# A change to a kernel

A Trainium2 kernel in raw Bass. Each change is traced through the code before it is run; then its result is given, and at the end why.

## The inputs

From the reference program:

~~~python
kernel_name = 'mk_flamingo_gated_d2_seqx_r4_2a418d'
~~~

The reference program's inputs, by name, type and shape:

~~~text
x: float32 [8, 100, 256]
ctx_768: float32 [8, 361, 192]
mask_BxS2_bk0: bool [8, 361]
g_xattn: float32 [2]
g_ffn: float32 [2]
L0_xattn_Wq: float32 [256, 512]
L0_xattn_Wk: float32 [192, 512]
L0_xattn_Wv: float32 [192, 512]
L0_xattn_Wo: float32 [512, 256]
L0_xattn_bo: float32 [256]
L0_ffn_wf: float32 [256, 256]
L0_ffn_uf: float32 [256, 256]
L0_ffn_bf: float32 [256]
L0_ffn_wi: float32 [256, 256]
L0_ffn_ui: float32 [256, 256]
L0_ffn_bi: float32 [256]
L0_ffn_wc: float32 [256, 256]
L0_ffn_uc: float32 [256, 256]
L0_ffn_bc: float32 [256]
L0_ffn_wo: float32 [256, 256]
L0_ffn_uo: float32 [256, 256]
L0_ffn_bo: float32 [256]
L0_ffn_in_c: float32 [256]
L1_xattn_ln_x_g: float32 [192]
L1_xattn_ln_x_b: float32 [192]
L1_xattn_ln_l_g: float32 [256]
L1_xattn_ln_l_b: float32 [256]
L1_xattn_qn_g: float32 [64]
L1_xattn_kn_g: float32 [64]
L1_xattn_Wq: float32 [256, 256]
L1_xattn_Wkv: float32 [512, 192]
L1_xattn_Wlkv: float32 [512, 256]
L1_xattn_Wo: float32 [256, 256]
L1_xattn_bo: float32 [256]
L1_ffn_router_w: float32 [32, 256]
L1_ffn_router_bias: float32 [32]
L1_ffn_gate_w: float32 [32, 128, 256]
L1_ffn_up_w: float32 [32, 128, 256]
L1_ffn_down_w: float32 [32, 256, 128]
L1_ffn_sgate_w: float32 [512, 256]
L1_ffn_sup_w: float32 [512, 256]
L1_ffn_sdown_w: float32 [256, 512]
~~~

## The kernel

This version passes the check below. Parts that the changes do not touch are left out, as marked.

~~~python
import concourse.bass as bass
from concourse import mybir
from contextlib import ExitStack
NB = 8
S = 100
D = 256
KD = D // 128
C = 192
CR = C - 128
L = 361
LT = 3
LP = LT * 128
LR = L - 2 * 128
H0 = 8
H1 = 4
DH = 64
I0 = H0 * DH
I1 = H1 * DH
NK1 = LP + S
NE = 32
NSH = 4
TOK = NB * S
HALF = TOK // 2
BIG = 1e30
# ... lines 25 to 27 left out
        self.at, self.kind, self.count, self.high = {}, {}, {}, {}
# ... lines 29 to 31 left out
        for n, (key, kind) in enumerate(seq):
# ... lines 33 to 40 left out
    def bank(self, key):
        return self.banks[self.at[key] % len(self.banks)]
    def done(self, key):
        return self.at[key] + 1
    def emptied(self, key):
        return self.count[key]
# ... lines 47 to 49 left out
def build(nc, x, ctx, ctx_t, mask, rows, gate_rows, cols, w0, wo0, wffn, wlat, wctx, wo1, wrt, wmoe, ident_in, sel_in, out):
    F = mybir.dt.float32
    R = mybir.dt.float32r
    BF = mybir.dt.bfloat16
# ... lines 54 to 56 left out
    LE = L + 1
    with ExitStack() as stack, ExitStack() as early, ExitStack() as mid, ExitStack() as late:
        def sb(name, shape, dt=F, where=stack):
            return where.enter_context(nc.sbuf_tensor(name, shape, dt))
        def sem(name):
# ... lines 62 to 73 stand in the diff
        unit = sb("unit", [128, 1])
        nhalf = sb("nhalf", [128, 16])
        X = sb("X", [S, NB, D])
        xnfull = sb("XN", [128, NB * D])
        XN = xnfull[0:S, :].rearrange("p (b n) -> p b n", b=NB)
        WH = sb("WH", [128, 8 * KD * D], R)
        WL = sb("WL", [128, 8 * KD * D], R)
        Wrt = sb("Wrt", [128, KD, NE])
        P = sb("P", [S, 3, 512])
        PTs = sb("PTs", [128, 2, 4 * S])
        osb = sb("osb", [S, 2, I0])
        oTh = sb("oTh", [128, 2, 4, S], R)
        oTl = sb("oTl", [128, 2, 4, S], R)
        bn = sb("bn", [S, 6])
        bnc = sb("bnc", [128, LT, 6])
        MV = sb("MV", [128, 4, NB, 2])
        RS = sb("RS", [128, 4, NB])
# ... lines 91 to 100 left out
        bob = sb("bob", [S, 3, D])
        lmax = sb("lmax", [S, NB])
        lsum = sb("lsum", [S, NB])
        lrec = sb("lrec", [S, NB])
        def halves(t, lo, hi, k):
            return t[:, lo:hi].rearrange("p (k n) -> p k n", k=k)
        WF = [t[:, :].rearrange("p (g k n) -> p g k n", g=8, k=KD) for t in (WH, WL)]
# ... lines 108 to 128 stand in the diff
        v1flat = V1[:, :, :, :].rearrange("p b t n -> p (b t n)")
        ctok = xnfull[:, 0:2 * LT * C].rearrange("p (s t n) -> p s t n", s=2, t=LT)
        cval = xnfull[:, 2 * LT * C:2 * LT * C + 2 * LP].rearrange("p (k n) -> p k n", k=2)
        cells = [sb(n, [128, KD, S], R, mid) for n in ("cellH", "cellL")]
        mask8 = sb("mask8", [1, NB, L], mybir.dt.uint8, mid)
# ... lines 134 to 144 left out
        after = mid
# ... lines 146 to 166 left out
        w3b = take(v1flat, NB * 3 * NE // 2, S).bitcast(BF).rearrange("p (b n) -> p b n", b=NB)
        wT3 = take(v1flat, TOK // 2, 96).bitcast(BF)
# ... lines 169 to 181 stand in the diff
                 "st1", "rs1", "xn1", "j2", "e2a", "e2v", "h2",
                 "gated", "sigd", "tand", "celld", "cell_hi", "cell_lo",
                 "cst", "crs", "cnd", "cvald", "cnh", "cnl", "ksqd", "kss", "knd", "wctx_split", "lat_hi", "lat_lo",
                 "st2", "rs2", "z2d", "zh", "zl", "j3", "e3a", "e3v", "h3", "qss", "qknd",
                 "st3", "rs3", "y4", "j4", "e4v", "lsub", "lexp", "w3r",
# ... lines 187 to 210 stand in the diff
            if t + 1 < NB:
                seq += [(("ct", t + 1, i), "dve") for i in range(LT)]
            if t > 0:
                seq += [(("kt", t - 1, i), "dve") for i in range(LT)]
        J2 = Jobs([bank[0], bank[1], bank[6], bank[7]], seq)
# ... lines 216 to 218 left out
        seq = []
# ... lines 220 to 225 left out
        HEADS0 = NB * H0
        SBANK = [bank[2], bank[3], bank[6]]
        block = stack.enter_context(nc.Block())
        @block.sync
        def _(sp):
            def load_ct(b):
                s = b % 2
                if b >= 2:
                    sp.wait_ge(ct_split, 2 * (b - 1))
                sp.dma_start(cT[:, s, :, :], ctx_t[:, b, :].rearrange("(k p) n -> p k n", p=128)).then_inc(ld_ct[s], 16)
            def load_ck(b):
                s = b % 2
# ... lines 238 to 263 stand in the diff
                load_ck(b)
            sp.wait_ge(j2, len(J2.left))
            sp.wait_ge(cell_lo, NB + 1)
            sp.dma_start(rawlat[:, 0:6 * D].rearrange("p (k n) -> p k n", k=KD), wlat.rearrange("(k p) n -> p k n", p=128)).then_inc(ld_lat, 16)
            sp.dma_start(rawlat[:, 6 * D:8 * D].rearrange("p (k n) -> p k n", k=KD), wo1.rearrange("(k p) n -> p k n", p=128)).then_inc(ld_lat, 16)
            sp.wait_ge(pvd, HEADS0 + NB * H1)
# ... lines 270 to 284 left out
        def _(pool):
            chain = [0]
            def own(ins):
                chain[0] += 1
                ins.then_inc(plink, 1)
                pool.wait_ge(plink, chain[0])
            def split(dst, src, done):
                own(pool.tensor_copy(dst[0], src))
# ... lines 293 to 341 stand in the diff
            split([Wctx[i][:, :, :] for i in range(2)], ctxraw[:, :, :], wctx_split)
            pool.wait_ge(ld_mask, 16)
            own(pool.memset(maskb[:, :, 0:LP], -BIG))
            own(pool.memset(maskb[:, :, LP:NK1], 0.0))
            pool.tensor_scalar(maskb[:, :, 0:L], mask8[:, :, :], BIG, -BIG, ALU.mult, ALU.add).then_inc(init, 1)
            def context_scale(b):
                s = b % 2
                pool.wait_ge(cst, b + 1)
                power(rstdc[:, s, :], mvc[:, s, :, 1], LT).then_inc(crs, 1)
# ... lines 351 to 403 left out
        def _(pe):
            def empty(jobs, key, ev):
                before = jobs.before(key)
                if before:
                    pe.wait_ge(ev[before[0]], before[1])
            def emptied(jobs, key, ev):
                eng, n = jobs.emptied(key)
                pe.wait_ge(ev[eng], n)
# ... lines 412 to 414 left out
            def product(dst, w, v, start, stop, skip=False):
                pe.matmul(dst, w[0], v[0], start=start, stop=False, skip_group_check=skip)
                pe.matmul(dst, w[0], v[1], start=False, stop=False, skip_group_check=skip)
                return pe.matmul(dst, w[1], v[0], start=False, stop=stop, skip_group_check=skip)
# ... lines 419 to 447 left out
            def heads(n, g0, sc, pv, tiles):
# ... lines 449 to 454 left out
                pv(n - 1)
            def turn_rows(jobs, key, sem_out, src, n):
# ... lines 457 to 547 stand in the diff
                for i in range(LT):
                    key = ("ct", b, i)
# ... lines 550 to 552 left out
                    m.then_inc(j2, 1)
# ... lines 554 to 587 left out
            def gates_c(t):
                pe.wait_ge(cell_hi, t + 1)
                for low in range(2):
                    if low:
                        pe.wait_ge(cell_lo, t + 1)
                    for g in range(3):
                        for m in range(KD):
                            for k in range(KD):
# ... lines 596 to 599 left out
                                else:
                                    for half in w:
                                        pe.matmul(gate_out(t, g, m), half, cells[0][:, k, :], start=False, stop=False,
# ... lines 603 to 610 stand in the diff
                gates_c(t)
# ... lines 612 to 619 left out
            pe.wait_ge(e2v, J2.total["dve"])
# ... lines 621 to 627 stand in the diff
                    key = ("hx", b)
                    empty(J3, key, E3)
                    dst = J3.bank(key)[0:S, 0:D]
# ... lines 631 to 646 left out
                def sc(h):
                    o = 64 * (h % 2)
                    score(HEADS0 + r * H1 + h, qT1[o:o + 64, r, h // 2, :], kT1[o:o + 64, r, h // 2, :], NK1, maskb[0:1, r, :])
                def pv(h):
                    values(HEADS0 + r * H1 + h, h, NB + r, lambda i, k: V1[0:k, r, i, h * DH:(h + 1) * DH], [128, 128, 128, S])
# ... lines 652 to 760 left out
        def _(act):
            def job(sem_in, jobs, key):
# ... lines 763 to 769 stand in the diff
                if g >= 3:
                    act.wait_ge(ptd, g - 2)
                act.activation(P[:, g % 3, 0:nk], SBANK[g % 3][0:S, 0:nk], ACT.Exp, bias=nmax[:, g:g + 1],
                               accum_out=esum[:, g:g + 1]).then_inc(expd, 1)
            def turned(g, tiles):
                act.wait_ge(ptd, g + 1)
                if g >= 2:
                    act.wait_ge(pvd, g - 1)
                copy(PTs[:, g % 2, 0:tiles * S], bank[4 + g % 2][:, 0:tiles * S]).then_inc(pt_a, 1)
            def heads(n, g0, nk, tiles):
                for h in range(n):
                    if (g0 + h) % 2 == 0:
                        turned(g0 + h, tiles)
                    if h + 3 < n:
# ... lines 784 to 818 stand in the diff
                    act.wait_ge(j2, J2.done(("kv", b - 1, LT - 1)))
                copy(cnT[0][:, :, :], cval).then_inc(cnh, 1)
# ... lines 821 to 916 left out
        def _(dve):
            chain = [0]
            def own(ins):
                chain[0] += 1
                ins.then_inc(link, 1)
                dve.wait_ge(link, chain[0])
            def job(sem_in, jobs, key):
                dve.wait_ge(sem_in, jobs.done(key))
            def stats(src, p, b, done):
# ... lines 926 to 930 left out
                dve.tensor_scalar(mv[:, 1:2], mv[:, 1:2], 1e-5, None, ALU.add).then_inc(done, 1)
            def standardise(b, p):
                return dve.tensor_scalar(XN[:, b, :], X[:, b, :], MV[0:S, p, b, 0:1], RS[0:S, p, b:b + 1], ALU.subtract, ALU.mult)
            def low(jobs, key, hsem, dst, src, hi):
                dve.wait_ge(hsem, jobs.high[key])
# ... lines 936 to 960 stand in the diff
                dve.wait_ge(scored, g + 1)
                dve.tensor_reduce(nmax[:, g:g + 1], SBANK[g % 3][0:S, 0:nk], AX.X, ALU.max, negate=True).then_inc(maxed, 1)
            def turned(g, tiles):
                dve.wait_ge(ptd, g + 1)
                dve.wait_ge(pvd, g - 1) if g >= 2 else None
                dve.tensor_copy(PTs[:, g % 2, 0:tiles * S], bank[4 + g % 2][:, 0:tiles * S]).then_inc(pt_v, 1)
            def heads(n, g0, nk, tiles):
                for h in range(n):
                    if (g0 + h) % 2:
                        turned(g0 + h, tiles)
                    if h + 3 < n:
                        maximum(g0 + h + 3, nk)
            def normalise(bt, g0, n):
# ... lines 974 to 980 left out
            def output(jobs, j, h, e, b, gain, n):
                s = b % 2
                key = ("ot", b)
                src = chunks(jobs.bank(key)[:, 0:n * S], n)
                low(jobs, key, h, oTl[:, s, 0:n, :], src, oTh[:, s, 0:n, :]).then_inc(e, 1)
                key = ("wo", b)
                job(j, jobs, key)
# ... lines 988 to 1028 stand in the diff
                dve.tensor_copy(cells[0][:, :, :], cell[:, t % 2, :, :]).then_inc(cell_hi, 1)
                dve.wait_ge(cell_hi, t + 1)
                dve.tensor_tensor(cells[1][:, :, :], cell[:, t % 2, :, :], cells[0][:, :, :].bitcast(F), ALU.subtract).then_inc(cell_lo, 1)
# ... lines 1032 to 1071 left out
            def key_turn(b):
                for i in range(LT):
                    key = ("kt", b, i)
                    job(j2, J2, key)
                    dve.tensor_copy(kT1[:, b, :, i * 128:(i + 1) * 128], chunks(J2.bank(key)[:, 0:D], KD)).then_inc(e2v, 1)
            dve.wait_ge(j1, len(J1.left))
# ... lines 1078 to 1088 stand in the diff
            context_stats(1)
# ... lines 1090 to 1114 left out
            for r in ROUNDS:
# ... lines 1116 to 1162 left out
                if real(r + 2):
# ... lines 1164 to 1166 left out
                    dve.tensor_scalar(ssq[:, b, :], ssq[:, b, :], 1.0 / DH, 1e-16, ALU.mult, ALU.max).then_inc(qss, 1)
                if real(r):
                    heads(H1, HEADS0 + r * H1, NK1, 4)
                    normalise(NB + r, HEADS0 + r * H1, H1)
# ... lines 1171 to 1177 stand in the diff
            def router_2():
                dve.wait_ge(lexp, 1)
# ... lines 1180 to 1255 left out
    def chunks(w):
        return w.reshape(-1, KD, 128, 128).transpose(0, 2, 1, 3).reshape(-1, 128, D)
# ... lines 1258 to 1293 left out
~~~

## The check

Each version is built for the chip and then run in the instruction-level simulator with its race detector on. The run must end, and the outputs must be finite and agree with the reference within bounds. A version can fail by a data race, a semaphore race, a deadlock, NaN or inf, wrong values, a read of memory that it has not written, or a refusal by the build. The simulator fills memory that was never written with NaN and refuses most reads of bytes that still belong to an earlier tile.

## Change 1, to the kernel above

~~~diff
--- before.py
+++ after.py
@@ -62,12 +62,12 @@
             return stack.enter_context(nc.semaphore(name))
         ident = sb("ident", [128, 128])
         identb = sb("identb", [128, 128], BF)
-        ROWS = 4 + 3 * D + NE
+        ROWS = 4 + NE
         rowb = sb("rowb", [128, ROWS])
         GB = sb("GB", [2, 4 * D], R)
         ones2 = sb("ones2", [2, 128], R)
         onesb = sb("onesb", [1, 128], BF)
-        maskb = sb("maskb", [1, NB, NK1], BF)
+        maskb = sb("maskb", [2, NB, NK1], BF)
         colv = sb("colv", [128, 12])
         gains = sb("gains", [128, 4])
         qk_gain = sb("qk_gain", [128, 1])
@@ -108,21 +108,21 @@
         Wlat = [halves(t, 0, 6 * D, KD) for t in (WH, WL)]
         Wo1 = [halves(t, 6 * D, 8 * D, KD) for t in (WH, WL)]
         Wexp = [halves(t, 8 * D, 14 * D, 2) for t in (WH, WL)]
+        xTH = sb("xTH", [128, KD, TOK], R)
+        xTL = sb("xTL", [128, KD, TOK], R)
         W0 = [sb(n, [128, 4, KD, I0], R, early) for n in ("W0H", "W0L")]
         Wk0, Wv0, Wq0, Wo0 = ([t[:, i, :, :] for t in W0] for i in range(4))
         Wo0 = [t.rearrange("p k (a n) -> p (k a) n", n=D) for t in Wo0]
         kT0 = [sb(n, [128, 2, 4, LE], R, early) for n in ("kT0H", "kT0L")]
         v0 = sb("v0", [128, 2, LT, I0], F, early)
         cT = sb("cT", [128, 2, 2, LE], F, early)
-        cTs = [sb(n, [128, 2, LE], R, early) for n in ("cTH", "cTL")]
-        qT0 = [sb(n, [128, 2, 4, S], R, early) for n in ("qT0H", "qT0L")]
-        xnT0 = [sb(n, [128, 2, KD, S], R, early) for n in ("xnT0H", "xnT0L")]
-        raw = sb("raw", [128, 8 * KD * D], F, early)
-        GBraw = P[0:2, 1:3, :].rearrange("p a n -> p (a n)")
-        GBlow = osb[0:2, :, :].rearrange("p a n -> p (a n)")
+        cTs = [sb(n, [128, 2, 2, LE], R, early) for n in ("cTH", "cTL")]
+        qT0 = [sb(n, [128, 2, 4, 2 * S], R, early) for n in ("qT0H", "qT0L")]
+        xnT0 = [sb(n, [128, KD, 2 * S], R, early) for n in ("xnT0H", "xnT0L")]
+        raw = sb("raw", [128, 2, KD * I0], F, early)
+        rawq = xnfull[:, 4 * D:8 * D]
+        GBraw = maskb[:, :, :].rearrange("p b n -> p (b n)")[:, 0:8 * D].bitcast(F)
         early.close()
-        xTH = sb("xTH", [128, KD, TOK], R, mid)
-        xTL = sb("xTL", [128, KD, TOK], R, mid)
         kT1 = sb("kT1", [128, NB, KD, NK1], F, mid)
         V1 = sb("V1", [128, NB, LT + 1, I1], F, mid)
         k1flat = kT1[:, :, :, :].rearrange("p b k n -> p (b k n)")
@@ -169,13 +169,13 @@
         sel = take(v1flat, NE * 64, 96).bitcast(BF)
         mid.close()
         bank = [stack.enter_context(nc.psum_tensor(f"bank{i}", [128, 512], F)) for i in range(8)]
-        names = ["ld_x", "ld_small", "ld_wk", "ld_wv", "ld_wq", "ld_wo", "ld_wf", "ld_w1", "ld_lat", "ld_sel", "ld_mask",
+        names = ["ld_x", "ld_small", "ld_wk", "ld_wv", "ld_wq", "ld_wo", "ld_w1", "ld_lat", "ld_sel", "ld_mask",
                  "init",
                  "initv",
                  "link",
                  "plink",
                  "alink",
-                 "tanh_g", "wsplit0", "wo_split", "wf_split", "gb_split", "ct_split",
+                 "tanh_g", "whi", "wsplit0", "wo_split", "wf_split", "gb_split", "ct_split",
                  "st0", "rs0", "xn0",
                  "j1", "e1a", "e1v", "h1",
                  "scored", "maxed", "expd", "ptd", "pt_a", "pt_v", "pvd", "normed",
@@ -187,24 +187,29 @@
                  "g_ready", "u_ready", "wb_ready", "sild", "wbd", "swd", "prodd", "hhi", "hlo", "downd", "wes",
                  "oev", "oea", "jf", "fin", "stored"]
         sems = {n: sem(n) for n in names}
-        (ld_x, ld_small, ld_wk, ld_wv, ld_wq, ld_wo, ld_wf, ld_w1, ld_lat, ld_sel, ld_mask, init, initv, link, plink, alink,
-         tanh_g, wsplit0, wo_split, wf_split, gb_split, ct_split, st0, rs0, xn0, j1, e1a, e1v, h1, scored, maxed, expd, ptd,
+        (ld_x, ld_small, ld_wk, ld_wv, ld_wq, ld_wo, ld_w1, ld_lat, ld_sel, ld_mask, init, initv, link, plink, alink,
+         tanh_g, whi, wsplit0, wo_split, wf_split, gb_split, ct_split, st0, rs0, xn0, j1, e1a, e1v, h1, scored, maxed, expd, ptd,
          pt_a, pt_v, pvd, normed, st1, rs1, xn1, j2, e2a, e2v, h2, gated, sigd, tand, celld, cell_hi, cell_lo, cst, crs, cnd,
          cvald, cnh, cnl, ksqd, kss, knd, wctx_split, lat_hi, lat_lo, st2, rs2, z2d, zh, zl, j3, e3a, e3v, h3, qss, qknd,
          st3, rs3, y4, j4, e4v, lsub, lexp, w3r, g_ready, u_ready, wb_ready, sild, wbd, swd, prodd, hhi, hlo, downd, wes,
          oev, oea, jf, fin, stored) = (sems[n] for n in names)
         ld_ct = [sem("ld_ct0"), sem("ld_ct1")]
         ld_ck = [sem("ld_ck0"), sem("ld_ck1")]
+        ld_wf = [sem("ld_wf0"), sem("ld_wf1")]
         ld_we = [sem("ld_we0"), sem("ld_we1")]
-        seq = []
-        for b in range(NB + 1):
-            if b < NB:
-                seq += [(("k", b, c), "both") for c in range(4)] + [(("xt", b), "both"), (("v", b, 0), "act"), (("v", b, 1), "act"),
-                                                                    (("q", b), "both"), (("v", b, 2), "dve")]
-            if b > 0:
-                seq += [(("ot", b - 1), "both"), (("wo", b - 1), "dve")]
-        J1 = Jobs(bank[0:2], seq)
-        seq = [(("xt", b), "both") for b in range(NB)] + [(("ct", 0, i), "dve") for i in range(LT)]
+        def beside0(b, h):
+            n = b + 1
+            table = {0: [("x1", b - 2), ("xt", n)], 1: [("k", n, 0)], 2: [("q", n, 0), ("ot", b - 1)], 3: [("q", n, 1), ("k", n, 1)],
+                     4: [("k", n, 2), ("wo", b - 1)], 5: [("k", n, 3)], 6: [("v", n, 0), ("v", n, 1)], 7: [("v", n, 2)]}
+            return [key for key in table[h] if 0 <= key[1] < NB and (key[0] not in ("xt", "q") or key[1] % 2 == 0)]
+        BEFORE0 = [("xt", 0)] + [("k", 0, c) for c in range(4)] + [("q", 0, i) for i in range(2)] + [("v", 0, i) for i in range(LT)]
+        AFTER0 = [("x1", NB - 2), ("ot", NB - 1), ("wo", NB - 1), ("x1", NB - 1)]
+        def left_by(key):
+            if key[0] == "v":
+                return "dve" if key[2] == LT - 1 else "act"
+            return "dve" if key[0] == "wo" else "both"
+        J1 = Jobs(bank[0:2], [(key, left_by(key)) for key in BEFORE0 + [k for b in range(NB) for h in range(H0) for k in beside0(b, h)] + AFTER0])
+        seq = [(("ct", 0, i), "dve") for i in range(LT)]
         for t in range(NB + 1):
             if t < NB:
                 seq += [(("kv", t, i), "act") for i in range(LT)]
@@ -238,26 +243,36 @@
                 if b >= 2:
                     sp.wait_ge(j2, J2.done(("ct", b - 2, LT - 1)))
                 sp.dma_start(ctok[:, s, :, :], ctx[b, :, :].rearrange("(t p) c -> p t c", p=128)).then_inc(ld_ck[s], 16)
-            rawk = raw[:, :].rearrange("p (g k n) -> p g k n", g=4, k=KD)
+            def as_rows(w):
+                return w.rearrange("(k p) n -> p k n", p=128)
             load_ct(0)
             for g, s in ((0, ld_wk), (1, ld_wv)):
-                sp.dma_start(rawk[:, g, :, :], w0[g, :, :].rearrange("(k p) n -> p k n", p=128)).then_inc(s, 16)
-            sp.dma_start(X[:, :, :], x.rearrange("b s d -> s b d")).then_inc(ld_x, 16)
-            sp.dma_start(ident[:, :], ident_in).then_inc(ld_x, 16)
-            sp.dma_start(rawk[:, 2, :, :], w0[2, :, :].rearrange("(k p) n -> p k n", p=128)).then_inc(ld_wq, 16)
-            sp.dma_start(raw[:, 6 * I0:8 * I0].rearrange("p (k n) -> p k n", k=4), wo0.rearrange("(k p) n -> p k n", p=128)).then_inc(ld_wo, 16)
+                sp.dma_start(raw[:, g, :].rearrange("p (k n) -> p k n", k=KD), as_rows(w0[g, :, :])).then_inc(s, 16)
+                if g == 0:
+                    sp.dma_start(ident[:, :], ident_in).then_inc(ld_x, 16)
+                    sp.dma_start(X[:, :, :], x.rearrange("b s d -> s b d")).then_inc(ld_x, 16)
+                    sp.dma_start(rawq.rearrange("p (k n) -> p k n", k=KD), as_rows(w0[2, :, :])).then_inc(ld_wq, 16)
             load_ct(1)
-            sp.dma_start(Wrt[:, :, :], wrt.rearrange("(k p) n -> p k n", p=128)).then_inc(ld_w1, 16)
-            sp.wait_ge(wsplit0, 3)
-            sp.wait_ge(wo_split, 1)
-            sp.dma_start(raw[:, :].rearrange("p (g k n) -> p g k n", g=8, k=KD), wffn.rearrange("g (k p) n -> p g k n", p=128)).then_inc(ld_wf, 16)
-            for b in range(2, NB):
+            sp.wait_ge(wsplit0, 1)
+            sp.dma_start(raw[:, 0, :].rearrange("p (k n) -> p k n", k=4), as_rows(wo0)).then_inc(ld_wo, 16)
+            sp.dma_start(Wrt[:, :, :], as_rows(wrt)).then_inc(ld_w1, 16)
+            for i in range(4):
+                if i == 0:
+                    sp.wait_ge(wsplit0, 2)
+                elif i == 1:
+                    sp.wait_ge(wo_split, 1)
+                else:
+                    sp.wait_ge(wf_split, i - 1)
+                sp.dma_start(raw[:, (i + 1) % 2, :].rearrange("p (g k n) -> p g k n", g=2, k=KD),
+                             wffn[2 * i:2 * i + 2, :, :].rearrange("g (k p) n -> p g k n", p=128)).then_inc(ld_wf[(i + 1) % 2], 16)
+                if i + 2 < NB:
+                    load_ct(i + 2)
+            for b in range(6, NB):
                 load_ct(b)
             sp.wait_ge(j1, len(J1.left))
-            sp.wait_ge(wf_split, 8)
+            sp.wait_ge(wf_split, 4)
             sp.dma_start(ctxraw[:, :, :], wctx.rearrange("(k p) n -> p k n", p=128)).then_inc(ld_w1, 16)
             sp.dma_start(mask8[:, :, :], mask).then_inc(ld_mask, 16)
-            sp.wait_ge(j2, J2.done(("xt", NB - 1)))
             load_ck(0)
             load_ck(1)
             for b in range(2, NB):
@@ -293,49 +308,43 @@
                 pool.tensor_tensor(dst[1], src, dst[0].bitcast(F), ALU.subtract).then_inc(done, 1)
             def power(dst, src, width):
                 return pool.tensor_tensor(dst, src, nhalf[0:dst.shape[0], 0:width], ALU.pow)
-            pool.dma_start(rowb[:, :], rows.partition_broadcast(128)).then_inc(ld_small, 16)
+            pool.dma_start(rowb[:, 0:4], rows[0:4].partition_broadcast(128)).then_inc(ld_small, 16)
+            pool.dma_start(bob[:, :, :], rows[4:4 + 3 * D].partition_broadcast(S)).then_inc(ld_small, 16)
             pool.dma_start(colv[:, :], cols).then_inc(ld_small, 16)
             pool.dma_start(GBraw, gate_rows).then_inc(ld_small, 16)
+            pool.dma_start(rowb[:, 4:ROWS], rows[4 + 3 * D:4 + 3 * D + NE].partition_broadcast(128)).then_inc(ld_small, 16)
             pool.memset(nhalf[:, :], -0.5).then_inc(init, 1)
             pool.memset(unit[:, :], 1.0).then_inc(init, 1)
-            own(pool.memset(P[:, 0, :], 0.0))
-            pool.tensor_scalar(ones2[:, :], P[0:2, 0, 0:128], 1.0, None, ALU.add).then_inc(init, 2)
+            own(pool.memset(P[:, :, :], 0.0))
+            pool.tensor_scalar(ones2[:, :], P[0:2, 0, 0:128], 1.0, None, ALU.add).then_inc(init, 1)
             pool.memset(onesb[:, :], 1.0).then_inc(init, 1)
             def split_ct(b):
                 s = b % 2
                 pool.wait_ge(ld_ct[s], 16 * (b // 2 + 1))
-                if b:
-                    pool.wait_ge(j1, J1.done(("v", b - 1, 2)))
-                own(pool.tensor_copy(cTs[0][:, :, :], cT[:, s, :, :]))
-                pool.tensor_tensor(cTs[1][:, :, :], cT[:, s, :, :], cTs[0][:, :, :].bitcast(F), ALU.subtract).then_inc(ct_split, 2)
-            split_ct(0)
-            pool.wait_ge(init, 5)
-            pool.wait_ge(st0, 1)
-            power(RS[0:S, 0, 0:1], MV[0:S, 0, 0, 1:2], 1).then_inc(rs0, 1)
-            pool.wait_ge(ld_small, 48)
-            pool.wait_ge(ld_x, 32)
-            own(pool.tensor_copy(GB[:, :], GBraw))
-            own(pool.tensor_tensor(GBlow, GBraw, GB[:, :].bitcast(F), ALU.subtract))
-            own(pool.tensor_scalar(GBlow, GBlow, ident[0:2, 1:2], None, ALU.mult))
-            own(pool.tensor_scalar(GBraw, GB[:, :].bitcast(F), ident[0:2, 0:1], None, ALU.mult))
-            pool.tensor_tensor(GB[:, :], GBraw, GBlow, ALU.add).then_inc(gb_split, 1)
-            pool.wait_ge(gb_split, 1)
-            own(pool.memset(P[:, 1:3, :], 0.0))
-            pool.tensor_copy(lrec[0:1, 0:1], P[0:1, 1, 0:1]).then_inc(init, 1)
+                if b >= 2:
+                    pool.wait_ge(j1, J1.done(("v", b - 2, 2)))
+                own(pool.tensor_copy(cTs[0][:, s, :, :], cT[:, s, :, :]))
+                pool.tensor_tensor(cTs[1][:, s, :, :], cT[:, s, :, :], cTs[0][:, s, :, :].bitcast(F), ALU.subtract).then_inc(ct_split, 1)
+            pool.wait_ge(init, 4)
+            def power0(b):
+                pool.wait_ge(st0, b + 1)
+                power(RS[0:S, 0, b:b + 1], MV[0:S, 0, b, 1:2], 1).then_inc(rs0, 1)
+            power0(0)
+            power0(1)
+            split_ct(1)
             pool.wait_ge(ld_wo, 16)
-            split([Wo0[i].rearrange("p k n -> p (k n)") for i in range(2)], raw[:, 6 * I0:8 * I0], wo_split)
+            split([Wo0[i].rearrange("p k n -> p (k n)") for i in range(2)], raw[:, 0, :], wo_split)
             for b in range(NB):
-                if b + 1 < NB:
-                    pool.wait_ge(st0, b + 2)
-                    power(RS[0:S, 0, b + 1:b + 2], MV[0:S, 0, b + 1, 1:2], 1).then_inc(rs0, 1)
-                    split_ct(b + 1)
+                if b + 2 < NB:
+                    split_ct(b + 2)
+                    power0(b + 2)
                 if b:
                     pool.wait_ge(st1, b)
                     power(RS[0:S, 1, b - 1:b], MV[0:S, 1, b - 1, 1:2], 1).then_inc(rs1, 1)
-                if b == 0:
-                    pool.wait_ge(ld_wf, 16)
-                n = KD * D
-                split([WH[:, b * n:(b + 1) * n], WL[:, b * n:(b + 1) * n]], raw[:, b * n:(b + 1) * n], wf_split)
+                if b < 4:
+                    n = 2 * KD * D
+                    pool.wait_ge(ld_wf[(b + 1) % 2], 16 * (b // 2 + 1))
+                    split([WH[:, b * n:(b + 1) * n], WL[:, b * n:(b + 1) * n]], raw[:, (b + 1) % 2, :], wf_split)
             pool.wait_ge(st1, NB)
             power(RS[0:S, 1, NB - 1:NB], MV[0:S, 1, NB - 1, 1:2], 1).then_inc(rs1, 1)
             pool.wait_ge(ld_w1, 32)
@@ -457,91 +466,93 @@
                 for k in range(n):
                     m = pe.transpose(jobs.bank(key)[:, k * S:(k + 1) * S], src[:, k * 128:(k + 1) * 128], ident[0:S, 0:S])
                 m.then_inc(sem_out, 1)
-            def project(b):
-                s = b % 2
-                pe.wait_ge(ct_split, 2 * (b + 1))
-                if b == 0:
-                    pe.wait_ge(wsplit0, 1)
-                for c in range(4):
-                    key = ("k", b, c)
-                    empty(J1, key, E1)
+            def beside(key):
+                name, b = key[0:2]
+                empty(J1, key, E1)
+                dst = J1.bank(key)
+                if name == "xt":
+                    pe.wait_ge(xn0, b + 2)
+                    for k in range(KD):
+                        for i in range(2):
+                            m = pe.transpose(dst[:, (k * 2 + i) * S:(k * 2 + i + 1) * S], XN[:, b + i, k * 128:(k + 1) * 128], ident[0:S, 0:S])
+                elif name == "x1":
+                    pe.wait_ge(xn1, b + 1)
+                    turn_rows(J1, key, j1, XN[:, b, :], KD)
+                elif name == "k":
+                    c = key[2]
+                    pe.wait_ge(ct_split, b + 1)
+                    if b == 0:
+                        pe.wait_ge(wsplit0, 1)
                     for k, r in ((0, 128), (1, CR)):
-                        m = product(J1.bank(key)[:, 0:LE], [w[0:r, k, c * 128:(c + 1) * 128] for w in Wk0],
-                                    [t[0:r, k, :] for t in cTs], k == 0, k == 1)
-                    m.then_inc(j1, 1)
-                key = ("xt", b)
-                pe.wait_ge(xn0, b + 1)
-                empty(J1, key, E1)
-                turn_rows(J1, key, j1, XN[:, b, :], KD)
-                def values_of(i):
-                    key = ("v", b, i)
+                        m = product(dst[:, 0:LE], [w[0:r, k, c * 128:(c + 1) * 128] for w in Wk0],
+                                    [t[0:r, b % 2, k, :] for t in cTs], k == 0, k == 1)
+                elif name == "v":
+                    i = key[2]
                     n = min(128, L - i * 128)
-                    if b == 0 and i == 0:
+                    if b == 0:
                         pe.wait_ge(wsplit0, 2)
-                    empty(J1, key, E1)
                     for k, r in ((0, 128), (1, CR)):
-                        m = product(J1.bank(key)[0:n, :], [t[0:r, k, i * 128:i * 128 + n] for t in cTs],
+                        m = product(dst[0:n, :], [t[0:r, b % 2, k, i * 128:i * 128 + n] for t in cTs],
                                     [w[0:r, k, :] for w in Wv0], k == 0, k == 1)
-                    m.then_inc(j1, 1)
-                values_of(0)
-                values_of(1)
-                key = ("q", b)
-                if b == 0:
-                    pe.wait_ge(wsplit0, 3)
-                emptied(J1, ("xt", b), E1)
-                empty(J1, key, E1)
-                for c in range(4):
-                    for k in range(KD):
-                        m = product(J1.bank(key)[:, c * S:(c + 1) * S], [w[:, k, c * 128:(c + 1) * 128] for w in Wq0],
-                                    [t[:, s, k, :] for t in xnT0], k == 0, k == KD - 1)
+                elif name == "q":
+                    if b == 0:
+                        pe.wait_ge(wsplit0, 3)
+                    emptied(J1, ("xt", b), E1)
+                    for i in range(2):
+                        c = key[2] * 2 + i
+                        for k in range(KD):
+                            m = product(dst[:, i * 2 * S:(i + 1) * 2 * S], [w[:, k, c * 128:(c + 1) * 128] for w in Wq0],
+                                        [t[:, k, :] for t in xnT0], k == 0, k == KD - 1)
+                elif name == "ot":
+                    pe.wait_ge(normed, b + 1)
+                    turn_rows(J1, key, j1, osb[:, b % 2, :], 4)
+                else:
+                    if b == 0:
+                        pe.wait_ge(wo_split, 1)
+                    emptied(J1, ("ot", b), E1)
+                    for c in range(4):
+                        m = product(dst[0:S, 0:D], [t[:, b % 2, c, :] for t in (oTh, oTl)], [w[:, c, :] for w in Wo0], c == 0, c == 3)
+                if name in ("x1", "ot"):
+                    return
                 m.then_inc(j1, 1)
-                values_of(2)
-            def output0(b):
-                s = b % 2
-                key = ("ot", b)
-                pe.wait_ge(normed, b + 1)
-                empty(J1, key, E1)
-                turn_rows(J1, key, j1, osb[:, s, :], 4)
-                emptied(J1, key, E1)
-                key = ("wo", b)
-                empty(J1, key, E1)
-                for c in range(4):
-                    m = product(J1.bank(key)[0:S, 0:D], [t[:, s, c, :] for t in (oTh, oTl)], [w[:, c, :] for w in Wo0], c == 0, c == 3)
-                m.then_inc(j1, 1)
+            def score0(g):
+                b, h = divmod(g, H0)
+                o = 64 * (h % 2)
+                if h == 0:
+                    emptied(J1, ("q", b - b % 2, 1), E1)
+                if h % 2 == 0:
+                    emptied(J1, ("k", b, h // 2), E1)
+                lo = b % 2 * S
+                score(g, [t[o:o + 64, b // 2 % 2, h // 2, lo:lo + S] for t in qT0], [t[o:o + 64, b % 2, h // 2, :] for t in kT0], LE, None)
+            def values0(g):
+                b, h = divmod(g, H0)
+                if h == 0:
+                    for i in range(LT):
+                        emptied(J1, ("v", b, i), E1)
+                values(g, h, b, lambda i, k: v0[0:k, b % 2, i, h * DH:(h + 1) * DH], [128, 128, LR])
             pe.wait_ge(ld_x, 32)
-            for b in range(NB):
-                s = b % 2
-                project(b)
-                def sc(h):
-                    o = 64 * (h % 2)
-                    score(b * H0 + h, [t[o:o + 64, s, h // 2, :] for t in qT0], [t[o:o + 64, s, h // 2, :] for t in kT0], LE, None)
-                def pv(h):
-                    if h == 0:
-                        for i in range(LT):
-                            emptied(J1, ("v", b, i), E1)
-                    values(b * H0 + h, h, b, lambda i, k: v0[0:k, s, i, h * DH:(h + 1) * DH], [128, 128, LR])
-                emptied(J1, ("q", b), E1)
-                for h in range(3):
-                    sc(h)
-                if b:
-                    if b == 1:
-                        pe.wait_ge(wo_split, 1)
-                    output0(b - 1)
-                if b == 0:
-                    pe.wait_ge(init, 6)
-                heads(H0, b * H0, sc, pv, LT)
-            output0(NB - 1)
-            pe.wait_ge(wf_split, 8)
+            for key in BEFORE0:
+                beside(key)
+            for g in range(3):
+                score0(g)
+            pe.wait_ge(init, 4)
+            for g in range(HEADS0):
+                turn(g, LT)
+                if g + 3 < HEADS0:
+                    score0(g + 3)
+                for key in beside0(g // H0, g % H0):
+                    beside(key)
+                if g:
+                    values0(g - 1)
+            values0(HEADS0 - 1)
+            for key in AFTER0:
+                beside(key)
+            pe.wait_ge(wf_split, 4)
             pe.wait_ge(gb_split, 1)
             pe.wait_ge(e1v, J1.total["dve"])
             pt_wait(HEADS0 - 2)
             pt_wait(HEADS0 - 1)
             pe.wait_ge(normed, NB)
-            for b in range(NB):
-                key = ("xt", b)
-                pe.wait_ge(xn1, b + 1)
-                empty(J2, key, E2)
-                turn_rows(J2, key, j2, XN[:, b, :], KD)
             def context_turn(b):
                 s = b % 2
                 pe.wait_ge(cnd, b + 1)
@@ -603,8 +614,6 @@
                                                   skip_group_check=True)
                         if low and g:
                             last.then_inc(gated, 1)
-            for b in range(NB):
-                emptied(J2, ("xt", b), E2)
             gates_x(0)
             context_turn(0)
             for t in range(NB):
@@ -621,7 +630,7 @@
             pe.wait_ge(e2a, J2.total["act"])
             pe.wait_ge(cell_lo, NB + 1)
             pe.wait_ge(tand, NB)
-            pe.wait_ge(init, 7)
+            pe.wait_ge(init, 5)
             def round1(r):
                 if real(r + 4):
                     b = r + 4
@@ -763,7 +772,17 @@
                 act.wait_ge(sem_in, jobs.done(key))
             def copy(dst, src, scale=1.0):
                 return act.activation(dst, src, ACT.Copy, scale=scale)
-            act.wait_ge(ld_small, 48)
+            def high(dst, src):
+                act.activation(dst, src, ACT.Copy).then_inc(whi, 1)
+            act.wait_ge(ld_ct[0], 16)
+            high(cTs[0][:, 0, :, :], cT[:, 0, :, :])
+            act.wait_ge(ld_wk, 16)
+            high(W0[0][:, 0, :, :], raw[:, 0, :].rearrange("p (k n) -> p k n", k=KD))
+            act.wait_ge(ld_wq, 16)
+            high(W0[0][:, 2, :, :], rawq.rearrange("p (k n) -> p k n", k=KD))
+            act.wait_ge(ld_wv, 16)
+            high(W0[0][:, 1, :, :], raw[:, 1, :].rearrange("p (k n) -> p k n", k=KD))
+            act.wait_ge(ld_small, 80)
             act.activation(gains[:, :], rowb[:, 0:4], ACT.Tanh).then_inc(tanh_g, 1)
             def exps(g, nk):
                 act.wait_ge(maxed, g + 1)
@@ -784,35 +803,45 @@
                         exps(g0 + h + 3, nk)
             def chunks(ap, k):
                 return ap.rearrange("p (k n) -> p k n", k=k)
-            act.wait_ge(init, 6)
-            for b in range(NB):
+            def beside(key):
+                name, b = key[0:2]
                 s = b % 2
-                if b >= 2:
-                    act.wait_ge(scored, H0 * (b - 1))
-                for c in range(4):
-                    job(j1, J1, ("k", b, c))
-                    copy(kT0[0][:, s, c, :], J1.bank(("k", b, c))[:, 0:LE]).then_inc(h1, 1)
-                job(j1, J1, ("xt", b))
-                copy(xnT0[0][:, s, :, :], chunks(J1.bank(("xt", b))[:, 0:KD * S], KD)).then_inc(h1, 1)
-                if b >= 2:
-                    act.wait_ge(pvd, H0 * (b - 1))
-                for i in range(2):
-                    job(j1, J1, ("v", b, i))
-                    copy(v0[:, s, i, :], J1.bank(("v", b, i))[:, :]).then_inc(e1a, 1)
-                job(j1, J1, ("q", b))
-                copy(qT0[0][:, s, :, :], chunks(J1.bank(("q", b))[:, 0:4 * S], 4), DH ** -0.5).then_inc(h1, 1)
-                for h in range(3):
-                    exps(b * H0 + h, L)
-                if b:
-                    job(j1, J1, ("ot", b - 1))
-                    copy(oTh[:, 1 - s, :, :], chunks(J1.bank(("ot", b - 1))[:, 0:4 * S], 4)).then_inc(h1, 1)
-                heads(H0, b * H0, L, LT)
-            job(j1, J1, ("ot", NB - 1))
-            copy(oTh[:, (NB - 1) % 2, :, :], chunks(J1.bank(("ot", NB - 1))[:, 0:4 * S], 4)).then_inc(h1, 1)
+                src = J1.bank(key)
+                if name == "wo" or key[0:1] + key[2:] == ("v", LT - 1):
+                    return
+                job(j1, J1, key)
+                if name == "xt":
+                    copy(xnT0[0][:, :, :], chunks(src[:, 0:4 * S], KD)).then_inc(h1, 1)
+                elif name == "x1":
+                    copy(xTH[:, :, b * S:(b + 1) * S], chunks(src[:, 0:KD * S], KD)).then_inc(h1, 1)
+                elif name == "k":
+                    if key[2] == 0 and b >= 2:
+                        act.wait_ge(scored, H0 * (b - 1))
+                    copy(kT0[0][:, s, key[2], :], src[:, 0:LE]).then_inc(h1, 1)
+                elif name == "v":
+                    if key[2] == 0 and b >= 2:
+                        act.wait_ge(pvd, H0 * (b - 1))
+                    copy(v0[:, s, key[2], :], src[:, :]).then_inc(e1a, 1)
+                elif name == "q":
+                    i = key[2] * 2
+                    copy(qT0[0][:, b // 2 % 2, i:i + 2, :], chunks(src[:, 0:4 * S], 2), DH ** -0.5).then_inc(h1, 1)
+                else:
+                    copy(oTh[:, s, :, :], chunks(src[:, 0:4 * S], 4)).then_inc(h1, 1)
+            for key in BEFORE0:
+                beside(key)
+            act.wait_ge(init, 4)
+            for g in range(3):
+                exps(g, L)
+            for g in range(HEADS0):
+                if g % 2 == 0:
+                    turned(g, LT)
+                if g + 3 < HEADS0:
+                    exps(g + 3, L)
+                for key in beside0(g // H0, g % H0):
+                    beside(key)
+            for key in AFTER0:
+                beside(key)
             act.wait_ge(j1, len(J1.left))
-            for b in range(NB):
-                job(j2, J2, ("xt", b))
-                copy(xTH[:, :, b * S:(b + 1) * S], chunks(J2.bank(("xt", b))[:, 0:KD * S], KD)).then_inc(h2, 1)
             def context_high(b):
                 act.wait_ge(cvald, b + 1)
                 if b:
@@ -936,25 +965,19 @@
                 return dve.tensor_tensor(dst, src, hi.bitcast(F), ALU.subtract)
             def chunks(ap, k):
                 return ap.rearrange("p (k n) -> p k n", k=k)
-            rawk = raw[:, :].rearrange("p (g k n) -> p g k n", g=4, k=KD)
-            for g, arrived in ((0, ld_wk), (1, ld_wv), (2, ld_wq)):
-                if g == 2:
-                    dve.wait_ge(ld_x, 32)
-                    stats(X[:, 0, :], 0, 0, st0)
-                dve.wait_ge(arrived, 16)
-                own(dve.tensor_copy(W0[0][:, g, :, :], rawk[:, g, :, :]))
-                dve.tensor_tensor(W0[1][:, g, :, :], rawk[:, g, :, :], W0[0][:, g, :, :].bitcast(F), ALU.subtract).then_inc(wsplit0, 1)
-            dve.tensor_copy(identb[:, :], ident[:, :]).then_inc(initv, 1)
-            dve.wait_ge(tanh_g, 1)
-            GATE = (0, 2, 1)
-            for i in range(3):
-                dve.tensor_scalar(bob[:, i, :], rowb[0:S, 4 + i * D:4 + (i + 1) * D], gains[0:S, GATE[i]:GATE[i] + 1], None,
-                                  ALU.mult).then_inc(initv, 1)
-            own(dve.tensor_scalar(qk_gain[:, :], colv[:, 8:9], colv[:, 9:10], DH ** -0.5, ALU.mult, ALU.mult))
-            dve.wait_ge(initv, 4)
-            def normalise_rows(b):
-                dve.wait_ge(rs0, b + 1)
-                standardise(b, 0).then_inc(xn0, 1)
+            def low_part(dst, src, hi, n, done):
+                dve.wait_ge(whi, n)
+                dve.tensor_tensor(dst, src, hi.bitcast(F), ALU.subtract).then_inc(done, 1)
+            low_part(cTs[1][:, 0, :, :], cT[:, 0, :, :], cTs[0][:, 0, :, :], 1, ct_split)
+            low_part(W0[1][:, 0, :, :], raw[:, 0, :].rearrange("p (k n) -> p k n", k=KD), W0[0][:, 0, :, :], 2, wsplit0)
+            dve.wait_ge(ld_x, 32)
+            stats(X[:, 0, :], 0, 0, st0)
+            stats(X[:, 1, :], 0, 1, st0)
+            dve.wait_ge(rs0, 1)
+            standardise(0, 0).then_inc(xn0, 1)
+            dve.wait_ge(rs0, 2)
+            standardise(1, 0).then_inc(xn0, 1)
+            def put_bias(b):
                 dve.wait_ge(xn0, b + 1)
                 own(dve.tensor_tensor(X[:, b, :], X[:, b, :], bob[:, 0, :], ALU.add))
             def maximum(g, nk):
@@ -988,41 +1011,92 @@
                 dve.scalar_tensor_tensor(out=X[:, b, :], in0=jobs.bank(key)[0:S, 0:D], scalar=gain, in1=X[:, b, :],
                                          op0=ALU.mult, op1=ALU.add).then_inc(e, 1)
                 dve.wait_ge(e, jobs.emptied(key)[1])
-            normalise_rows(0)
-            for b in range(NB):
+            def beside(key):
+                name, b = key[0:2]
                 s = b % 2
-                if b + 1 < NB:
-                    stats(X[:, b + 1, :], 0, b + 1, st0)
-                for c in range(4):
-                    key = ("k", b, c)
-                    low(J1, key, h1, kT0[1][:, s, c, :], J1.bank(key)[:, 0:LE], kT0[0][:, s, c, :]).then_inc(e1v, 1)
-                key = ("xt", b)
-                low(J1, key, h1, xnT0[1][:, s, :, :], chunks(J1.bank(key)[:, 0:KD * S], KD), xnT0[0][:, s, :, :]).then_inc(e1v, 1)
-                key = ("q", b)
-                dve.wait_ge(h1, J1.high[key])
-                dve.scalar_tensor_tensor(out=qT0[1][:, s, :, :].rearrange("p k n -> p (k n)"), in0=J1.bank(key)[:, 0:4 * S], scalar=DH ** -0.5,
-                                         in1=qT0[0][:, s, :, :].bitcast(F).rearrange("p k n -> p (k n)"),
-                                         op0=ALU.mult, op1=ALU.subtract).then_inc(e1v, 1)
-                key = ("v", b, 2)
-                job(j1, J1, key)
-                dve.tensor_copy(v0[0:LR, s, 2, :], J1.bank(key)[0:LR, :]).then_inc(e1v, 1)
-                for h in range(3):
-                    maximum(b * H0 + h, L)
-                if b:
-                    output(J1, j1, h1, e1v, b - 1, gains[0:S, 0:1], 4)
+                src = J1.bank(key)
+                if name == "xt":
+                    low(J1, key, h1, xnT0[1][:, :, :], chunks(src[:, 0:4 * S], KD), xnT0[0][:, :, :]).then_inc(e1v, 1)
+                elif name == "x1":
+                    low(J1, key, h1, xTL[:, :, b * S:(b + 1) * S], chunks(src[:, 0:KD * S], KD), xTH[:, :, b * S:(b + 1) * S]).then_inc(e1v, 1)
+                elif name == "k":
+                    c = key[2]
+                    low(J1, key, h1, kT0[1][:, s, c, :], src[:, 0:LE], kT0[0][:, s, c, :]).then_inc(e1v, 1)
+                elif name == "v":
+                    if key[2] == LT - 1:
+                        job(j1, J1, key)
+                        dve.tensor_copy(v0[0:LR, s, 2, :], src[0:LR, :]).then_inc(e1v, 1)
+                elif name == "q":
+                    i = key[2] * 2
+                    dve.wait_ge(h1, J1.high[key])
+                    dve.scalar_tensor_tensor(out=qT0[1][:, b // 2 % 2, i:i + 2, :].rearrange("p k n -> p (k n)"), in0=src[:, 0:4 * S],
+                                             scalar=DH ** -0.5, in1=qT0[0][:, b // 2 % 2, i:i + 2, :].bitcast(F).rearrange("p k n -> p (k n)"),
+                                             op0=ALU.mult, op1=ALU.subtract).then_inc(e1v, 1)
+                elif name == "ot":
+                    low(J1, key, h1, oTl[:, s, :, :], chunks(src[:, 0:4 * S], 4), oTh[:, s, :, :]).then_inc(e1v, 1)
+                else:
+                    job(j1, J1, key)
+                    dve.scalar_tensor_tensor(out=X[:, b, :], in0=src[0:S, 0:D], scalar=gains[0:S, 0:1], in1=X[:, b, :],
+                                             op0=ALU.mult, op1=ALU.add).then_inc(e1v, 1)
+                    dve.wait_ge(e1v, J1.emptied(key)[1])
+            def put_gate_biases():
+                own(dve.tensor_copy(GB[:, :], GBraw))
+                own(dve.tensor_tensor(GBraw, GBraw, GB[:, :].bitcast(F), ALU.subtract))
+                own(dve.tensor_scalar(GB[:, :], GB[:, :].bitcast(F), ident[0:2, 0:1], None, ALU.mult))
+                dve.scalar_tensor_tensor(out=GB[:, :], in0=GBraw, scalar=ident[0:2, 1:2], in1=GB[:, :].bitcast(F),
+                                         op0=ALU.mult, op1=ALU.add).then_inc(gb_split, 1)
+            for key in BEFORE0:
+                if key == ("q", 0, 0):
+                    low_part(W0[1][:, 2, :, :], rawq.rearrange("p (k n) -> p k n", k=KD), W0[0][:, 2, :, :], 3, wsplit0)
+                if key == ("v", 0, 2):
+                    pass
+                if key == ("k", 0, 1):
+                    low_part(W0[1][:, 1, :, :], raw[:, 1, :].rearrange("p (k n) -> p k n", k=KD), W0[0][:, 1, :, :], 4, wsplit0)
+                beside(key)
+            for g in range(3):
+                maximum(g, L)
+            for g in range(HEADS0):
+                b, h = divmod(g, H0)
+                if g % 2:
+                    turned(g, LT)
+                if g + 3 < HEADS0:
+                    maximum(g + 3, L)
+                if b == 0 and h == 0:
+                    dve.wait_ge(tanh_g, 1)
+                    GATE = (0, 2, 1)
+                    for i in range(3):
+                        dve.tensor_scalar(bob[:, i, :], bob[:, i, :], gains[0:S, GATE[i]:GATE[i] + 1], None, ALU.mult).then_inc(initv, 1)
+                    dve.tensor_copy(identb[:, :], ident[:, :]).then_inc(initv, 1)
+                    own(dve.tensor_scalar(qk_gain[:, :], colv[:, 8:9], colv[:, 9:10], DH ** -0.5, ALU.mult, ALU.mult))
+                    dve.wait_ge(initv, 4)
+                if b == 0 and h in (3, 4):
+                    put_bias(h - 3)
+                if b == 1 and h == 0:
+                    put_gate_biases()
+                if h == 1 and b:
+                    normalise(b - 1, (b - 1) * H0, H0)
+                for key in beside0(b, h):
+                    beside(key)
+                if h == 3 and b + 2 < NB:
+                    stats(X[:, b + 2, :], 0, b + 2, st0)
+                if h == 5 and b:
                     stats(X[:, b - 1, :], 1, b - 1, st1)
-                heads(H0, b * H0, L, LT)
-                normalise(b, b * H0, H0)
-                if b + 1 < NB:
-                    normalise_rows(b + 1)
-                if b:
+                if h == 6 and b + 2 < NB:
+                    dve.wait_ge(rs0, b + 3)
+                    if b + 2 == 4:
+                        dve.wait_ge(wsplit0, 3)
+                    standardise(b + 2, 0).then_inc(xn0, 1)
+                    put_bias(b + 2)
+                if h == 7 and b:
                     dve.wait_ge(rs1, b)
                     standardise(b - 1, 1).then_inc(xn1, 1)
-            b = NB - 1
-            output(J1, j1, h1, e1v, b, gains[0:S, 0:1], 4)
-            stats(X[:, b, :], 1, b, st1)
-            dve.wait_ge(rs1, NB)
-            standardise(b, 1).then_inc(xn1, 1)
+            normalise(NB - 1, (NB - 1) * H0, H0)
+            for key in AFTER0:
+                if key == ("x1", NB - 1):
+                    stats(X[:, NB - 1, :], 1, NB - 1, st1)
+                    dve.wait_ge(rs1, NB)
+                    standardise(NB - 1, 1).then_inc(xn1, 1)
+                beside(key)
             def cell_parts(t):
                 if t:
                     dve.wait_ge(gated, 2 * t)
@@ -1078,11 +1152,6 @@
             for k in range(KD):
                 own(dve.tensor_copy(cell[:, 0, k, :], colv[:, 10 + k:11 + k].broadcast_to([128, S])))
             cell_parts(0)
-            for b in range(NB):
-                key = ("xt", b)
-                low(J2, key, h2, xTL[:, :, b * S:(b + 1) * S], chunks(J2.bank(key)[:, 0:KD * S], KD),
-                    xTH[:, :, b * S:(b + 1) * S]).then_inc(e2v, 1)
-            dve.wait_ge(j2, J2.done(("xt", NB - 1)))
             own(dve.memset(cval[:, 1, :], 0.0))
             context_stats(0)
             context_norm(0)
@@ -1171,7 +1240,7 @@
             def router_1():
                 dve.wait_ge(j4, 1)
                 own(dve.tensor_tensor(logit, bank[2][0:S, 0:NB * NE].rearrange("p (b n) -> p b n", b=NB),
-                                      rowb[0:S, 4 + 3 * D:ROWS].unsqueeze(1).broadcast_to([S, NB, NE]), ALU.add))
+                                      rowb[0:S, 4:ROWS].unsqueeze(1).broadcast_to([S, NB, NE]), ALU.add))
                 own(dve.memset(prob[:, :, NE:NE + 8], -1.0))
                 own(dve.tensor_reduce(lmax[:, :], logit, AX.X, ALU.max))
                 dve.tensor_tensor(logit, logit, lmax[:, :].unsqueeze(2).broadcast_to([S, NB, NE]), ALU.subtract).then_inc(lsub, 1)
~~~

### Trace

**Step 1. The hunks in order.**
- Tiles: `ROWS` shrinks to 4+NE. `maskb` grows to 2 partitions.
- `xTH`/`xTL` move to `stack`. `cTs` and `qT0` grow, and `raw` becomes two slots.
- `rawq` lies over `xnfull`, and `GBraw` lies over `maskb`.
- Semaphores: `whi` is new and `ld_wf` becomes a pair. The job list J1 is rebuilt through `beside0`, and J2 loses its `xt` keys.
- SP: loads are reordered. `wffn` arrives in four pieces through `raw[:, (i + 1) % 2, :]`, with `load_ct(i + 2)` between them.
- Pool: the row loads are split up, `init` is recounted, `split_ct` uses slots and adds 1 to `ct_split`, and there are four `wf_split` steps.
- PE, ACT, DVE: projections become `beside` jobs spread among the heads. `x1` moves from J2 to J1.
- DVE: `low_part`, `put_bias` and `put_gate_biases` are new. The router's row slice becomes `4:ROWS`.

**Step 2. Space.** The early group now takes:
- W0 32768, kT0 23168, v0 12288, cT 5792
- cTs 11584, qT0 12800, xnT0 3200, raw 8192

That makes 109792 B. The printed `stack` tiles come to:
- ident 512, identb 256, rowb 144, GB 4096, ones2 512, onesb 256, maskb 7744
- X 8192, XN 8192, WH and WL 32768, Wrt 256
- P 6144, PTs 3200, osb 4096, oTh and oTl 6400, bob 3072, xTH and xTL 12800
- about 710 of small tiles

That is about 99350 B, so the sum is near 209140 B against about 208 KiB. Lines 91 to 100 are left out. The visible indexing of their tiles (`nmax`, `esum`, `mvc`) points to small ones, but the total cannot be closed.

**Step 3. New aliases.** Does `rawq` collide with XN? It covers columns 4D to 8D, which are rows b=4..7. The first XN write there is `standardise(4, 0)`, held by `dve.wait_ge(wsplit0, 3)`. The third `wsplit0` increment is the low part of q, which itself waited for `whi` 3. The alias is ordered.

`GBraw` takes 2048 bf16 of the 3872 in a `maskb` row, which is 1024 floats. DVE reads it after `tanh_g`, which ACT raises after `ld_small` 80, the sum of five DMAs. Pool refills `maskb` after `ld_mask`, and SP issued that load after all of J1. That is ordered too.

**Step 4. `maskb` with two partitions.** The unchanged line is `pool.tensor_scalar(maskb[:, :, 0:L], mask8[:, :, :], BIG, -BIG, ...)`. Its output now names 2 partitions and its input `mask8` names 1. Row 1 of the mask is not visibly used, since the score call takes `maskb[0:1, r, :]`. Whether the builder refuses unequal partition counts is not shown; the Trainium skill does not say for the builder. The load `bob[:, :, :]` from `rows[4:4 + 3 * D].partition_broadcast(S)` pairs (100,3,256) with (100,768), with equal counts. Both stay open as possible refusals.

**Step 5. The `init` counts.** The increments are nhalf 1, unit 2, ones2 3, onesb 4. The waits on 4 in Pool, ACT and PE agree. The mask `tensor_scalar` makes 5, and PE waits 5.

**Step 6. `raw` slots.** Wo lands in slot 0 after `wsplit0` 1. The wffn pieces go like this:
- i=0: slot 1 after `wsplit0` 2
- i=1: slot 0 after `wo_split` 1
- i=2: slot 1 after `wf_split` 1
- i=3: slot 0 after `wf_split` 2

Pool waits `ld_wf[1]` 16, `ld_wf[0]` 16, `ld_wf[1]` 32, `ld_wf[0]` 32 for b=0..3. Slots and counts match.

**Step 7. `ct_split`.** Who increments it, and by how much? DVE's `low_part(cTs[1][:, 0, :, :], ..., 1, ct_split)` adds 1 for b=0. Pool's `split_ct` ends in `.then_inc(ct_split, 1)`, where it was 2 before. PE's wait was changed along with it, to `pe.wait_ge(ct_split, b + 1)`.

The SP wait stands in the unchanged body of `load_ct`: `if b >= 2: sp.wait_ge(ct_split, 2 * (b - 1))`. Do the counts still fit?

- Old: b=3 asks for 4, which was met after splits 0 and 1.
- New, b=2: asks for 2. Splits 0 (DVE) and 1 (Pool) give 2, so it is met and the DMA goes out.
- New, b=3: asks for 4, so splits 0, 1, 2 and 3 must all be done.

Split 3 begins with `pool.wait_ge(ld_ct[s], 16 * (b // 2 + 1))`, which is `ld_ct[1]` at 32. The first 16 came from `load_ct(1)`. The second 16 come only from `load_ct(3)`, which is the DMA behind SP's wait. After split 2, `ct_split` stands at 3 and nothing else raises it.

**Step 8. Can another path release it?** `load_ct(3)` is called at i=1 of the wffn loop, after the second wffn piece has been issued. SP stops there. Pool, at b=0, runs `split_ct(2)`, `power0(2)` and its weight split. At b=1 it enters `split_ct(3)` and waits for `ld_ct[1]` 32.

PE goes on with `k` of block 2, which needs `ct_split` 3, and that is met. During block 2 it reaches `("k", 3, 0)` and waits for 4. ACT then waits for `j1`, and DVE for `h1`. No printed line gives a fourth increment. All five streams block, whatever the timing.

**Step 9. The remaining J1 order.** The `xt` pairs fall on even n: during b=1, head 0, `xt` 2 needs `xn0` 4. DVE's `standardise(3)` belongs to b=1, head 6, and `xt` needs b+2=4. Is `xt` 2 asked for too early?

`beside0(1, 0)` gives n=2, so PE waits for `xn0` 4 at b=1, head 0. DVE produces `standardise(b + 2)` at head 6 of b, so b=0 gives row 2 and b=1 gives row 3. Row 3 comes after DVE's own `beside(("xt", 2))` at b=1, head 0, which waits for `h1` from ACT, hence for `j1` from PE.

The key filter needs a check: `key[1] % 2 == 0` holds for n=2, so the job is listed. PE waits for `xn0` 4, while DVE has given rows 0, 1 and 2, which is 3.

**Step 10. Recheck of that wait.** `n = b + 1` and table entry 0 is `("xt", n)`. With b=1 that is `("xt", 2)`, and `beside` says `pe.wait_ge(xn0, b + 2)` with b=2, so 4. DVE's increments are two at the start, then one at (b=0, h=6) for row 2, and row 3 only at (b=1, h=6). This is a second circle: PE at g=8 waits for row 3, and DVE at g=8 waits on `h1` for the `xt` 2 job. It comes at block 1, possibly before the SP stall is felt. It rests on the printed loop alone and ends in the same way.

**Step 11. Weighing.** Two circular waits are certain on every schedule: `xn0` at block 1 (Step 10), and `ct_split` against `load_ct(3)` (Step 7). The shape mismatches of Step 4 could bring a refusal at build, which would come first, but no printed rule makes that certain. The forecast is that the run stops with the engines waiting on each other.

Verdict before the run: it deadlocks (chance of passing: 3 in 100).

### Result

The version was refused by the build.

~~~text
AssertionError: tensor_scalar partition size mismatch: AP[0] has 2 partitions, AP[1] has 1 partitions
  line 1360, in kernel: build(nc, *aps, out)
  line 299, in build: @block.gpsimd
  line 355, in _: pool.tensor_scalar(maskb[:, :, 0:L], mask8[:, :, :], BIG, -BIG, ALU.mult, ALU.add).then_inc(init, 1)
~~~

## Trying a fix

Step 4 named this mismatch: the message's 2 partitions are the output `maskb[:, :, 0:L]`, its 1 is `mask8[:, :, :]`. Writing only `maskb[0:1, :, 0:L]` keeps the two-row store. The waits of Steps 7 and 10 are mended too.

~~~diff
--- before.py
+++ after.py
@@ -237,5 +237,5 @@
                 s = b % 2
                 if b >= 2:
-                    sp.wait_ge(ct_split, 2 * (b - 1))
+                    sp.wait_ge(ct_split, b - 1)
                 sp.dma_start(cT[:, s, :, :], ctx_t[:, b, :].rearrange("(k p) n -> p k n", p=128)).then_inc(ld_ct[s], 16)
             def load_ck(b):
@@ -338,5 +338,7 @@
                 if b + 2 < NB:
                     split_ct(b + 2)
-                    power0(b + 2)
+                    if b % 2 == 0:
+                        power0(b + 2)
+                        power0(b + 3)
                 if b:
                     pool.wait_ge(st1, b)
@@ -353,5 +355,5 @@
             own(pool.memset(maskb[:, :, 0:LP], -BIG))
             own(pool.memset(maskb[:, :, LP:NK1], 0.0))
-            pool.tensor_scalar(maskb[:, :, 0:L], mask8[:, :, :], BIG, -BIG, ALU.mult, ALU.add).then_inc(init, 1)
+            pool.tensor_scalar(maskb[0:1, :, 0:L], mask8[:, :, :], BIG, -BIG, ALU.mult, ALU.add).then_inc(init, 1)
             def context_scale(b):
                 s = b % 2
@@ -1078,14 +1080,16 @@
                 for key in beside0(b, h):
                     beside(key)
-                if h == 3 and b + 2 < NB:
-                    stats(X[:, b + 2, :], 0, b + 2, st0)
+                if h == 3 and b % 2 == 0 and b + 2 < NB:
+                    for r in (b + 2, b + 3):
+                        stats(X[:, r, :], 0, r, st0)
                 if h == 5 and b:
                     stats(X[:, b - 1, :], 1, b - 1, st1)
-                if h == 6 and b + 2 < NB:
-                    dve.wait_ge(rs0, b + 3)
-                    if b + 2 == 4:
-                        dve.wait_ge(wsplit0, 3)
-                    standardise(b + 2, 0).then_inc(xn0, 1)
-                    put_bias(b + 2)
+                if h == 6 and b % 2 == 0 and b + 2 < NB:
+                    for r in (b + 2, b + 3):
+                        dve.wait_ge(rs0, r + 1)
+                        if r == 4:
+                            dve.wait_ge(wsplit0, 3)
+                        standardise(r, 0).then_inc(xn0, 1)
+                        put_bias(r)
                 if h == 7 and b:
                     dve.wait_ge(rs1, b)
~~~

Both operands now name one partition. `load_ct(3)` asks for splits 0 and 1 only, and rows 2 and 3 are both standardised in block 0, before `("xt", 2)`; later pairs follow the same pattern. The `st0`, `rs0` and `xn0` totals stay at eight. The remaining risks are left-out lines of `values`, `normalise` and `Jobs`, which the new head order may upset. Chance of passing: 66 in 100.

The patched version passed the check.

The run confirms that the patched version is built and ends within the check; it was not run on a chip. The patch cures the refusal and keeps the two-row store. The `ct_split` and row-pair hunks were not tested alone, so neither wait was seen to deadlock. The pair hunks give up the spacing of one row per block: rows 3, 5 and 7 are now prepared a block earlier.

## Why change 1 failed

The deciding rule comes from the message: the builder wants equal partition counts in the operands of this `tensor_scalar`. Before the change the bare `:` in dimension 0 was legal, because `maskb` and `mask8` had one partition each. Row 1 exists only for the gate load through `GBraw`, and the visible reader of the mask takes `maskb[0:1, r, :]`. The two memsets may keep `:` because they have no input tensor.

On a chip. The build refuses this version, so no program exists and nothing reaches a chip.

The trace in hindsight. Step 4 found the exact line and both counts, then left it open as a possible refusal, and Step 11 ranked it below the waits. A refusal comes before any wait, so this one hid whatever the run would have met.

Steps 7 and 10 name two circular waits that the code supports, though no version was run with the mask line mended and those waits left as they were. Step 8 lets PE reach the `k` jobs of blocks 2 and 3, but by Step 10 it already stops at `("xt", 2)`, before `("k", 2, 0)`.

Step 7 also passed over DVE and Pool both incrementing `ct_split` with no wait on `ct_split` between them. Pool's first increment follows `pool.wait_ge(st0, b + 1)` in `power0(1)`, and DVE raises `st0` after it issues its own `ct_split` increment. The patched version keeps that arrangement and passed.

To carry over. When a tile gains partitions so that another use can alias it, visit every unchanged instruction that takes it with `:` in dimension 0. In an elementwise one such as `tensor_scalar`, compare its partition count with the other operand's. Rank a mismatch there ahead of any run-time fault.
